# A change to a kernel

A Trainium2 kernel in raw Bass. Each change is traced through the code before it is run; then its result is given, and at the end why.

## The inputs

The reference program's inputs, by name, type and shape:

~~~text
x: float32 [2048, 128]
adj: int32 [2048, 2048]
L0_gnn_W: float32 [128, 128]
L0_gnn_b_W: float32 [128]
L0_gnn_a_vec: float32 [256]
L0_gnn_b_a: float32 [1]
L0_ffn_Wr: float32 [128, 64]
L0_ffn_br: float32 [64]
L0_ffn_W1: float32 [64, 128, 256]
L0_ffn_b1: float32 [64, 256]
L0_ffn_W2: float32 [64, 256, 128]
L0_ffn_b2: float32 [64, 128]
~~~

## The kernel

This version passes the check below. Parts that the changes do not touch are left out, as marked.

~~~python
# ... lines 1 to 7 stand in the diff
    P = 128
    N, D = x.shape
    T = N // P
    E = b2.shape[0]
    HID = w2.shape[2] * P
    HB = HID // P
    TOPK = 2
    GRP = 4
    START = [0, 4, 8, 11, 14, T]
    NG = len(START) - 1
    SIZE = [START[q + 1] - START[q] for q in range(NG)]
    SLOT = [0, GRP, 0, 3, 6]
    COUNTED = 3
# ... lines 21 to 35 stand in the diff
    EPS = 1e-5
# ... lines 37 to 42 stand in the diff
            return ctx.enter_context(nc.sbuf_tensor(name, shape, dt))
        def sem(name):
# ... lines 45 to 92 stand in the diff
        before = sb("before", [P, P], BF16)
        upto = sb("upto", [P, P], BF16)
# ... lines 95 to 104 stand in the diff
        expo = sb("expo", [P, T])
        wts = sb("wts", [P, 2 * D + E + 4])
        w_s, wt_s, wr_s = wts[:, 0:D], wts[:, D:2 * D + 1], wts[:, 2 * D + 1:2 * D + 1 + E]
        a_s, bw_c = wts[:, 2 * D + 1 + E:2 * D + 3 + E], wts[:, 2 * D + 3 + E:2 * D + 4 + E]
        a_sum = sb("a_sum", [P, 1])
        bss = sb("bss", [P, D + 1 + E])
        hbias, br_s = bss[:, 0:D + 1], bss[:, D + 1:D + 1 + E]
        b2_s = sb("b2_s", [TOPK * E, D])
# ... lines 113 to 125 left out
        hot = sb("hot", [P, TOPK, 2 * GRP, E])
        both = sb("both", [P, 2 * GRP, E], BF16)
# ... lines 128 to 130 left out
        rank = sb("rank", [P, TOPK, GRP])
        posf = sb("posf", [P, TOPK, GRP])
        pos = sb("pos", [P, T, TOPK], I32)
        gd = sb("gd", [P, GRP])
        ge = sb("ge", [P, GRP])
        gs = sb("gs", [P, GRP])
        gate = sb("gate", [P, TOPK, T])
# ... lines 138 to 146 stand in the diff
        s_pool = sem("s_pool")
        s_prep = sem("s_prep")
        s_stat = sem("s_stat")
        s_rstd = sem("s_rstd")
        s_norm = sem("s_norm")
        s_xT = sem("s_xT")
        s_xTs = sem("s_xTs")
# ... lines 154 to 160 left out
        s_z = sem("s_z")
# ... lines 162 to 165 left out
        s_lk = sem("s_lk")
# ... lines 167 to 187 left out
        s_pos = sem("s_pos")
        s_comb = sem("s_comb")
        s_pl = sem("s_pl")
        s_ct = sem("s_ct")
        s_cts = sem("s_cts")
        s_b2 = sem("s_b2")
        s_base = sem("s_base")
# ... lines 195 to 207 stand in the diff
        e_ha = sem("e_ha")
        e_hb = sem("e_hb")
        e_y = sem("e_y")
        e_acc = sem("e_acc")
        e_gated = sem("e_gated")
        e_put = sem("e_put")
        d_z = [sem(f"d_z{i}") for i in range(4)]
# ... lines 215 to 219 left out
        def hp(p, b):
            return bank[2 * (p % 2) + b][:, 0:P]
        def yp(p):
            return bank[4 + p % UY][:, 0:D]
        def xp(b):
            return bank[6 + b % 2][:, 0:P]
        def kept(q):
            return slice(SLOT[q], SLOT[q] + SIZE[q])
        def low(t):
            return low_r[:, t % 2, :]
        def load_words(engine, name, k, i0, i1):
            regs = [engine.alloc_register(f"{name}{i}") for i in range(i0, i1)]
            engine.load(regs, words[0:1, k, i0:i1])
# ... lines 233 to 240 stand in the diff
            for c in range(4):
# ... lines 242 to 260 stand in the diff
                sp.dma_start(zl[:, :, 4 * c:4 * c + 4, :], zt[:, :, 4 * c:4 * c + 4, :]).then_inc(d_z[c], 16)
            ot = out.rearrange("(t p) d -> p t d", p=P)
            for c in range(4):
                sp.wait_ge(s_f2, c + 1)
                sp.dma_start(ot[:, 4 * c:4 * c + 4, :], xs[:, 4 * c:4 * c + 4, :]).then_inc(d_out, 16)
            sp.wait_ge(d_out, 64)
        @block.gpsimd
        def _(pool):
            def link(ins, n=[0]):
                n[0] += 1
                ins.then_inc(s_pl, 1)
                pool.wait_ge(s_pl, n[0])
            def load(t):
                if t >= 4:
                    pool.wait_ge(s_pen, t - 3)
                pool.dma_start(adj_r[:, t % 4, :], adj[t * P:(t + 1) * P, :]).then_inc(d_adj[t % 4], 16)
            pool.memset(expo[:, :], -0.5)
            link(pool.memset(ident[:, :], 0.0))
            pool.affine_select(out=ident[:, :], in_=ident[:, :], compare_op=ALU.not_equal, fill=1.0,
                               base=0, pattern=[[-1, P]], channel_multiplier=1).then_inc(s_const, 1)
            pool.memset(h[:, :, D + 1:D + 2], 1.0).then_inc(s_pool, 1)
            link(pool.memset(ones[:, :], 1.0))
            pool.affine_select(out=before[:, :], in_=ones[:, :], compare_op=ALU.is_gt, fill=0.0,
                               base=0, pattern=[[1, P]], channel_multiplier=-1).then_inc(s_pool, 1)
            pool.affine_select(out=upto[:, :], in_=ones[:, :], compare_op=ALU.is_ge, fill=0.0,
                               base=0, pattern=[[1, P]], channel_multiplier=-1).then_inc(s_pool, 1)
            pool.iota(iota_i[:, :], pattern=[[1, P]], base=0, channel_multiplier=0)
            pool.iota(ids[:, :, :], pattern=[[1, T], [N, TOPK]], base=0, channel_multiplier=T)
            link(pool.iota(pidx_i[:, :], pattern=[[1, 1]], base=0, channel_multiplier=1))
            pool.tensor_copy(iota_p[:, :], iota_i[:, :])
            pool.tensor_copy(pidx[:, :], pidx_i[:, :])
# ... lines 292 to 297 left out
            def rstd_of(t):
                pool.wait_ge(s_mv2, t + 1)
                pool.tensor_scalar(ve2[:, t:t + 1], mv2[:, t, 1:2], EPS, None, ALU.add).then_inc(s_ve2, 1)
# ... lines 301 to 303 left out
                pool.tensor_scalar(nm2[:, t:t + 1], mv2[:, t, 0:1], rstd2[:, t:t + 1], -1.0, ALU.mult, ALU.mult).then_inc(s_nm2, 1)
            def counts(q):
# ... lines 306 to 308 left out
                for g in range(SIZE[q] - 1):
                    link(pool.tensor_tensor(cnt_t[:, g % 2, :], acc, b[:, g, :], ALU.add))
                    acc = cnt_t[:, g % 2, :]
                pool.tensor_tensor(cnt[:, q + 1, :], acc, b[:, SIZE[q] - 1, :], ALU.add).then_inc(s_cnt, 1)
            def place(q, t):
                pool.wait_ge(s_pos, q + 1)
                for k in range(TOPK):
                    pool.indirect_dma_start(table[:, :], bass.IndirectOffsetOnAxis(pos[:, t, k:k + 1], 0),
# ... lines 317 to 324 stand in the diff
                if s + 5 < T:
                    load(s + 5)
                for q in range(NG):
                    if s == CHOSEN[q] and q < COUNTED:
                        counts(q)
                    for j in range(SIZE[q]):
                        if s == CHOSEN[q] + 1 + (j if q == 0 else j // 2 if q == 1 else 0):
                            place(q, START[q] + j)
            pool.wait_ge(s_gidx, 1)
            pool.wait_ge(d_put, 16 * TOPK * T)
# ... lines 335 to 342 stand in the diff
            for b in range(NB):
                pairs_through = pool.value_load(rtab[:, b:b + 1], min_val=1, max_val=PAIRS)
                pool.wait_ge(e_acc, pairs_through)
                pool.nop(nofuse=True)
                pool.tensor_scalar(y_all[:, b, :], y_all[:, b, :], rows_in[:, b, GATE_COL:GATE_COL + 1], None, ALU.mult).then_inc(e_gated, 1)
                pool.wait_ge(e_gated, b + 1)
                pool.indirect_dma_start(result[:, :], bass.IndirectOffsetOnAxis(rows_in[:, b, ID_COL:ID_COL + 1].bitcast(I32), 0),
                                        y_all[:, b, :], None).then_inc(e_put, 16)
        @block.scalar
        def _(act):
            act.dma_start(wts[:, :], weights).then_inc(d_small, 16)
# ... lines 354 to 359 stand in the diff
            for b in range(4):
                act.wait_ge(s_tr, b + 1)
                act.activation(trow[:, 512 * b:512 * b + 512], bank[b][:, :], ACT.Copy, scale=-1.0).then_inc(s_trs, 1)
            def scores(t):
                if t == 0:
                    act.wait_ge(s_s8, 1)
                act.wait_ge(s_z, t + 1)
                act.activation(r8[:, t:t + 1], tneg[:, t:t + 1], ACT.Relu, bias=s8[:, t:t + 1], scale=SLOPE - 1.0).then_inc(s_rv, 1)
                act.wait_ge(s_rv, t + 1)
                act.activation(c_lo[:, t:t + 1], tneg[:, t:t + 1], ACT.Identity, bias=r8[:, t:t + 1], scale=-SLOPE).then_inc(s_lo, 1)
                act.wait_ge(s_lo, t + 1)
                act.activation(low(t), z_r[:, t % 3, :], ACT.Identity, bias=c_lo[:, t:t + 1], scale=SLOPE).then_inc(s_low, 1)
            def evac(t):
                for b in range(4):
# ... lines 374 to 376 left out
                    act.activation(pt_r[:, t % 2, CB * b:CB * b + CB, :].rearrange("p c i -> p (c i)"),
                                   bank[b][:, :], ACT.Exp, scale=-1.0).then_inc(s_ea, 1)
            def norm(t):
                act.wait_ge(s_nm2, t + 1)
                act.activation(rows_out[:, t, :, 0:D],
                               xs[:, t, :].rearrange("p (k d) -> p k d", k=1).to_broadcast([P, TOPK, D]),
                               ACT.Identity, bias=nm2[:, t:t + 1], scale=rstd2[:, t:t + 1]).then_inc(s_row, 1)
            def route_a(q):
                act.wait_ge(s_x2t, q + 1)
                n = SIZE[q] * P
                act.activation(x2T[:, 0:n], M0[:, 0:n], ACT.Copy).then_inc(s_x2s, 1)
# ... lines 388 to 399 left out
                    norm(s - 3)
                for q in range(NG):
                    if s == TURNED[q]:
                        route_a(q)
                    if s == CHOSEN[q]:
                        route_b(q)
# ... lines 406 to 423 stand in the diff
        @block.vector
        def _(dve):
            chain = [0]
            def link(ins):
                chain[0] += 1
                ins.then_inc(s_dve, 1)
                dve.wait_ge(s_dve, chain[0])
            def stats(c):
# ... lines 432 to 434 left out
                link(ins)
                for t in range(4 * c, 4 * c + 4):
                    ins = dve.bn_aggr(mv[:, t, :], st[:, t, :])
                link(ins)
                dve.tensor_scalar(ve[:, 4 * c:4 * c + 4], mv[:, 4 * c:4 * c + 4, 1], EPS, None, ALU.add).then_inc(s_stat, 1)
            def scale(c):
                dve.wait_ge(s_rstd, c + 1)
                for t in range(4 * c, 4 * c + 4):
                    ins = dve.tensor_scalar(xh[:, t, :], xs[:, t, :], mv[:, t, 0:1], rstd[:, t:t + 1], ALU.subtract, ALU.mult)
                ins.then_inc(s_norm, 1)
            def h_evac(c):
                dve.wait_ge(s_h, c + 1)
                dve.tensor_tensor(h[:, 2 * c:2 * c + 2, 0:D + 1],
                                  bank[4 + c % 4][:, 0:2 * (D + 1)].rearrange("p (t d) -> p t d", t=2),
                                  hbias[:, :].rearrange("p (t d) -> p t d", t=1).to_broadcast([P, 2, D + 1]),
# ... lines 450 to 456 stand in the diff
            scale(0)
            stats(2)
            scale(1)
            stats(3)
            dve.wait_ge(s_wa, 1)
            dve.tensor_copy(a2w[:, :], bank[4][:, 0:P])
            dve.tensor_copy(wt_s[:, D:D + 1], bank[5][:, 0:1])
            dve.tensor_tensor(hbias[:, D:D + 1], bank[6][:, 0:1], hbias[:, D:D + 1], ALU.add).then_inc(s_was, 1)
            def penalty(t):
                dve.wait_ge(d_adj[t % 4], 16 * (t // 4 + 1))
                if t >= 2:
                    dve.wait_ge(s_z, t - 1)
                dve.tensor_scalar(pen[:, t % 2, :], adj_r[:, t % 4, :], 0, PENALTY, ALU.is_le, ALU.mult).then_inc(s_pen, 1)
            def scores(t):
# ... lines 471 to 475 left out
                dve.tensor_tensor_reduce(out=z_r[:, t % 3, :], in0=pen[:, t % 2, :], in1=trow[:, :], scale=1.0,
                                         scalar=HIGHEST, op0=ALU.add, op1=ALU.min, accum_out=tneg[:, t:t + 1]).then_inc(s_z, 1)
            def leaky(t):
                dve.wait_ge(s_low, t + 1)
                z = z_r[:, t % 3, :]
                dve.scalar_tensor_tensor(z, z, tneg[:, t:t + 1], low(t), ALU.subtract, ALU.min).then_inc(s_lk, 1)
            def residual(t):
                dve.wait_ge(s_o, t + 1)
                dve.reciprocal(rinv[:, t:t + 1], OB[t % 2][:, D + 1:D + 2]).then_inc(s_ri, 1)
                dve.wait_ge(s_ri, t + 1)
                dve.scalar_tensor_tensor(xs[:, t, :], OB[t % 2][:, 0:D], rinv[:, t:t + 1], xs[:, t, :],
                                         ALU.mult, ALU.add).then_inc(s_x1, 1)
# ... lines 488 to 491 left out
            def top2(q):
                n = SIZE[q]
                dve.wait_ge(s_lgp, q + 1)
                dve.tensor_tensor(lg[:, 0:n, :], M0[:, 0:n * E].rearrange("p (g e) -> p g e", g=n),
                                  br_s[:, :].rearrange("p (g e) -> p g e", g=1).to_broadcast([P, n, E]), ALU.add).then_inc(s_lg, 1)
# ... lines 497 to 499 left out
                link(ins)
                dve.tensor_tensor(gd[:, 0:n], top8[:, 0:n, 1], top8[:, 0:n, 0], ALU.subtract).then_inc(s_gd, 1)
                for g in range(n):
                    ins = dve.max_index(idx8[:, g, :], top8[:, g, :], lg[:, g, :])
                link(ins)
                rows = slice(START[q], START[q + 1])
                link(dve.tensor_copy(idxf[:, rows, :], idx8[:, 0:n, 0:TOPK]))
                if q >= 2:
                    dve.wait_ge(s_cnt, min(q - 1, 2))
                for k in range(TOPK):
                    ins = dve.tensor_tensor(hot[:, k, kept(q), :],
                                            iota_e[:, :].rearrange("p (g e) -> p g e", g=1).to_broadcast([P, n, E]),
                                            idxf[:, rows, k:k + 1].to_broadcast([P, n, E]), ALU.is_equal)
                link(ins)
                dve.tensor_tensor(both[:, kept(q), :], hot[:, 0, kept(q), :], hot[:, 1, kept(q), :], ALU.add).then_inc(s_both, 1)
            def place(q):
# ... lines 516 to 518 left out
                link(dve.tensor_scalar(gs[:, 0:n], ge[:, 0:n], 1.0, None, ALU.add))
                link(dve.reciprocal(gate[:, 0, rows], gs[:, 0:n]))
                dve.tensor_tensor(gate[:, 1, rows], ge[:, 0:n], gate[:, 0, rows], ALU.mult).then_inc(s_gate, 1)
                dve.wait_ge(s_rk, q + 1)
                for k in range(TOPK):
                    ins = dve.tensor_tensor(rk[:, k, 0:n, :], M1[:, 0:n * E].rearrange("p (g e) -> p g e", g=n),
                                            hot[:, k, kept(q), :], ALU.mult)
                link(ins)
                link(dve.tensor_reduce(rank[:, :, 0:n], rk[:, :, 0:n, :], AX.X, ALU.add))
                link(dve.scalar_tensor_tensor(posf[:, :, 0:n], idxf[:, rows, :].rearrange("p g k -> p k g"), float(N),
                                              rank[:, :, 0:n], ALU.mult, ALU.add))
                dve.wait_ge(s_gate, q + 1)
                dve.tensor_copy(rows_out[:, rows, :, ID_COL].bitcast(I32), ids[:, rows, :])
                dve.tensor_copy(rows_out[:, rows, :, GATE_COL], gate[:, :, rows].rearrange("p k g -> p g k"))
                dve.tensor_copy(pos[:, rows, :].rearrange("p g k -> p k g"), posf[:, :, 0:n]).then_inc(s_pos, 1)
            def base(q):
                dve.wait_ge(s_b2, q + 1)
                xq = xs[:, START[q]:START[q + 1], :].rearrange("p g d -> p (g d)")
                dve.tensor_tensor(xq, xq, bank[q][:, 0:SIZE[q] * P], ALU.add).then_inc(s_base, 1)
# ... lines 538 to 548 left out
            dve.tensor_scalar(s8[:, :], h[:, :, D], 1.0 - SLOPE, None, ALU.mult).then_inc(s_s8, 1)
            scores(0)
            dve.wait_ge(s_pool, 4)
            for s in range(1, T + 5):
# ... lines 553 to 556 left out
                if 1 <= s <= T:
                    leaky(s - 1)
                if 0 <= s - 3 < T:
                    residual(s - 3)
                for q in range(NG):
                    if s == CHOSEN[q]:
# ... lines 563 to 622 stand in the diff
                    dve.wait_ge(e_acc, p)
                y = y_all[:, bass.ds(b, 1), :].rearrange("p b d -> p (b d)")
                dve.scalar_tensor_tensor(y, yp(p), mask[:, p:p + 1], y, ALU.mult, ALU.add).then_inc(e_acc, 1)
# ... lines 626 to 631 stand in the diff
                if p + 2 < PAIRS:
                    relu(p + 2)
                gather(p, block_of(dve, blocks, p))
                if p < T:
                    for k in range(TOPK):
                        ins = dve.tensor_scalar(comb[:, p, k, :], iota_e, idxf[:, p, k:k + 1], gate[:, k, p:p + 1], ALU.is_equal, ALU.mult)
                    if p == T - 1:
                        ins.then_inc(s_comb, 1)
            for q in range(NG):
                base(q)
            for c in range(4):
# ... lines 643 to 645 left out
                for k, done in enumerate((s_f1, s_f2)):
                    ct = slice(4 * c, 4 * c + 4)
                    dve.tensor_tensor(xs[:, ct, :], zl[:, k, ct, :], xs[:, ct, :], ALU.add).then_inc(done, 1)
                    dve.wait_ge(done, c + 1)
        @block.tensor
        def _(pe):
            pe.wait_ge(s_prep, 1)
            pe.matmul(bank[4][:, 0:P], w_s[:, :], a2rep[:, :], start=True, stop=True)
            pe.matmul(bank[5][:, 0:1], w_s[:, :], a_s[:, 0:1], start=True, stop=True)
            pe.matmul(bank[6][:, 0:1], bwrep[:, :], a_sum[:, :], start=True, stop=True).then_inc(s_wa, 1)
            pe.wait_ge(s_const, 1)
            def turn_x(b):
                pe.wait_ge(s_norm, b + 1)
                for c in range(CB):
                    ins = pe.transpose(bank[b][:, P * c:P * c + P], xh[:, CB * b + c, :], ident[:, :])
                ins.then_inc(s_xT, 1)
            def scores_row(b):
                pe.wait_ge(s_xTs, b + 1)
                pe.matmul(bank[b][:, :], a2w[:, :], xhT[:, 512 * b:512 * b + 512], start=True, stop=True).then_inc(s_tr, 1)
            def project(b):
                pe.wait_ge(s_xTs, b + 1)
                for c in (2 * b, 2 * b + 1):
                    if c >= 4:
                        pe.wait_ge(s_hs, c - 3)
                    for j in range(2):
                        t = 2 * c + j
                        ins = pe.matmul(bank[4 + c % 4][:, j * (D + 1):(j + 1) * (D + 1)], xhT[:, P * t:P * t + P],
# ... lines 673 to 687 left out
            def turn(t):
                pe.wait_ge(s_lk, t + 1)
                for b in range(4):
# ... lines 691 to 694 left out
                    for c in range(CB):
                        j = CB * b + c
                        ins = pe.transpose(bank[b][:, P * c:P * c + P], z_r[:, t % 3, P * j:P * j + P], ident[:, :])
                    ins.then_inc(s_pt, 1)
            def attend(t):
                if t >= 2:
                    pe.wait_ge(s_x1, t - 1)
                for j in range(T):
# ... lines 703 to 707 left out
                    ins = pe.matmul(OB[t % 2][:, 0:D + 2], pt_r[:, t % 2, j, :], h[:, j, :], start=(j == 0), stop=(j == T - 1))
                ins.then_inc(s_o, 1)
            def route_a(q):
# ... lines 711 to 713 left out
                for g in range(SIZE[q]):
                    ins = pe.transpose(M0[:, P * g:P * g + P], rows_out[:, START[q] + g, 0, 0:D], ident[:, :])
                ins.then_inc(s_x2t, 1)
            def route_b(q):
                pe.wait_ge(s_x2s, q + 1)
                for g in range(SIZE[q]):
                    ins = pe.matmul(M0[:, E * g:E * g + E], x2T[:, P * g:P * g + P], wr_s[:, :], start=True, stop=True)
# ... lines 721 to 724 left out
            def route_c(q):
# ... lines 726 to 729 left out
                for g in range(SIZE[q]):
                    rows = [(before, both[:, SLOT[q] + g, :])]
                    rows += [(ones, c) for c in earlier(q)]
                    rows += [(ones, both[:, SLOT[q] + j, :]) for j in range(g)]
                    for n, (lt, r) in enumerate(rows):
                        ins = pe.matmul(M1[:, E * g:E * g + E], lt[:, :], r, start=(n == 0), stop=(n == len(rows) - 1))
# ... lines 736 to 748 left out
                        route_b(q)
                    if s == CHOSEN[q] - 1:
                        route_c(q)
            total = earlier(NG)
            for n, c in enumerate(total):
                ins = pe.matmul(M0[0:E, 0:1], c, ones[:, 0:1], start=(n == 0), stop=(n == len(total) - 1))
# ... lines 755 to 814 stand in the diff
                pe.wait_ge(s_comb, 1)
                for g in range(SIZE[q]):
                    ins = pe.transpose(bank[q][:, P * g:P * g + P], comb[:, START[q] + g, :, :].rearrange("p k e -> p (k e)"), ident[:, :])
                ins.then_inc(s_ct, 1)
            for q in range(NG):
                pe.wait_ge(s_cts, q + 1)
                for g in range(SIZE[q]):
                    t = START[q] + g
                    ins = pe.matmul(bank[q][:, P * g:P * g + P], combT[:, P * t:P * t + P], b2_s[:, :], start=True, stop=True)
                ins.then_inc(s_b2, 1)
def kernel(**inputs):
    import numpy as np
    import concourse.bacc as bacc
# ... lines 828 to 841 stand in the diff
    arrays = {k: np.ascontiguousarray(v) for k, v in arrays.items()}
    nc = bacc.Bacc("TRN2", target_bir_lowering=False, num_devices=1)
    aps = [nc.dram_tensor(f"in_{k}", v.shape, mybir.dt.from_np(v.dtype), kind="ExternalInput").ap() for k, v in arrays.items()]
    out = nc.dram_tensor("out", a["x"].shape, mybir.dt.float32, kind="ExternalOutput").ap()
    build(nc, *aps, out)
    r = run_bass_kernel_spmd(nc, [{f"in_{k}": v for k, v in arrays.items()}], core_ids=[0])
    return r.results[0]["out"]
~~~

## The check

Each version is built for the chip and then run in the instruction-level simulator with its race detector on. The run must end, and the outputs must be finite and agree with the reference within bounds. A version can fail by a data race, a semaphore race, a deadlock, NaN or inf, wrong values, a read of memory that it has not written, or a refusal by the build. The simulator fills memory that was never written with NaN and refuses most reads of bytes that still belong to an earlier tile. The race detector takes semaphore waits and drains, with what follows from them, as order. Queue order serves between TensorE's matmuls and transposes, except in the row-tile case below; on another engine it does not order a compute instruction's write after an earlier compute instruction's read, whatever the distance. It also counts as data races, when nothing orders them, two engines on one PSUM bank and 32-partition quadrant, reads included; two matmuls from different row tiles of one tiling mode into one bank and quadrant; and two Pool instructions in which different Q7 cores both read or both write the same 16 partitions, the cores being counted from each operand's start partition. A wait on an engine's compute instruction covers its earlier compute instructions. Most reads of SBUF or PSUM bytes last written under another tensor's name are refused, padding included.

## Change 1, to the kernel above

~~~diff
--- before.py
+++ after.py
@@ -1,7 +1,7 @@
 from contextlib import ExitStack
 import concourse.bass as bass
 from concourse import mybir
-def build(nc, x, adj, weights, biases, w1b, w2, b2, out):
+def build(nc, x, adj, weights, biases, w1, b1, w2, b2, out):
     F32, BF16, I32, U32 = mybir.dt.float32, mybir.dt.bfloat16, mybir.dt.int32, mybir.dt.uint32
     ALU, ACT = mybir.AluOpType, mybir.ActivationFunctionType
     AX = mybir.AxisListType
@@ -21,15 +21,13 @@
     TURNED = [7, 11, 14, T, T + 2]
     CHOSEN = [9, 13, 15, T + 1, T + 3]
     CB = 4
-    W1W = HID + HB
     ROW = D + 2
     ID_COL, GATE_COL = D, D + 1
     NB = TOPK * N // P
-    LAST = E - 1
-    PAIRS = NB + LAST
-    UH, UY, UW, UG = 4, 2, 8, 8
+    PAIRS = NB + E - 1
+    UH, UY, UG = 4, 2, 8
+    UW, RING, LATE = 4, 48, 4
     PACK = 4
-    AHEAD = 4
     WORDS = -(-PAIRS // PACK)
     TAB = PACK * WORDS
     assert TOPK * E == P and TAB <= P and NB <= 32 and E <= 64
@@ -37,6 +35,8 @@
     SLOPE = 0.2
     PENALTY = 2.0 ** 53
     HIGHEST = 3.0e38
+    MAGIC = 1.5 * 2.0 ** 23
+    ROUND = (P - 1) / (2.0 * P)
     ctx = ExitStack()
     with ctx:
         def sb(name, shape, dt=F32):
@@ -45,48 +45,45 @@
             return ctx.enter_context(nc.semaphore(name))
         table = nc.dram_tensor("table", (E * N, ROW), I32, kind="Internal").ap()
         result = nc.dram_tensor("result", (TOPK * N, D), F32, kind="Internal").ap()
-        arena = sb("arena", [P, 12 * N + 2 * T])
+        HEAD = 8
+        arena = sb("arena", [P, HEAD * HID + 12 * N + 2 * T])
         def carver(at):
             def carve(width, *dims):
                 view = arena[:, at[0]:at[0] + width]
                 at[0] += width
                 return view
             return carve
-        carve = carver([0])
+        carve = carver([HEAD * HID])
+        trow = carve(N)
+        pen = carve(N).bitcast(BF16).rearrange("p (s n) -> p s n", s=2)
         adj_r = carve(2 * N).bitcast(BF16).rearrange("p (s n) -> p s n", s=4)
         low_r = carve(2 * N).rearrange("p (s n) -> p s n", s=2)
         z_r = carve(3 * N).rearrange("p (s n) -> p s n", s=3)
         pt_r = carve(2 * T * P).rearrange("p (s t i) -> p s t i", s=2, t=T)
-        trow = carve(N)
         h = carve(T * (D + 2)).rearrange("p (t d) -> p t d", t=T)
-        pen = carve(N).bitcast(BF16).rearrange("p (s n) -> p s n", s=2)
         carve = carver([0])
+        w1_all = carve(RING * HID)
+        w1s = w1_all.rearrange("p (e h) -> p e h", e=RING)
+        combT = w1_all[:, 0:N]
+        w1u = carve(UW * HID).rearrange("p (u h) -> p u h", u=UW)
         y_all = carve(NB * D).rearrange("p (b d) -> p b d", b=NB)
-        rows_in = carve(NB * ROW).rearrange("p (b w) -> p b w", b=NB)
         xT_all = carve(NB * P)
         hT = carve(UH * HB * P).rearrange("p (u b i) -> p u b i", u=UH, b=HB)
-        w1s = carve(UW * W1W).rearrange("p (u w) -> p u w", u=UW)
-        r_sums = carve(4 * TAB).rearrange("p (k i) -> p k i", k=4)
+        b1p = carve(HB * TAB).rearrange("p (b i) -> p b i", b=HB)
         words = carve(2 * WORDS).bitcast(I32).rearrange("p (k i) -> p k i", k=2)[0:1, :, :]
-        wsum = carve(4 * WORDS).rearrange("p (s k i) -> p s k i", s=2, k=2)[0:1, :, :, :]
-        least = carve(2 * TAB).rearrange("p (k i j) -> p k i j", k=2, j=PACK)[0:1, :, :, :]
-        blk_i, blk_s = (carve(TAB).bitcast(I32) for _ in range(2))
-        blk_f, blk, lo, hi, above, mask = (carve(TAB) for _ in range(6))
+        above, mask = (carve(TAB) for _ in range(2))
         w_later, w_here, w_done = (carve(NB)[0:E, :] for _ in range(3))
         in_block = carve(P)[0:E, :]
-        gidx_f = carve(NB)
         gidx = carve(NB).bitcast(I32)
         rtab = carve(NB).bitcast(I32)[0:1, :]
-        edge_i, edge_s = (carve(4).bitcast(I32)[0:E, :] for _ in range(2))
-        edge, edge_f, tiles, span = (carve(4)[0:E, :] for _ in range(4))
-        combT = carve(N)
         comb = carve(T * TOPK * E).rearrange("p (t k e) -> p t k e", t=T, k=TOPK)
         zl = xT_all.rearrange("p (k t d) -> p k t d", k=TOPK, t=T)
         xh, xhT = z_r[:, 1, :].rearrange("p (t d) -> p t d", t=T), z_r[:, 2, :]
         s8 = sb("s8", [P, T])
         xs = sb("xs", [P, T, D])
-        w2s = sb("w2s", [P, E, HB, D])
+        w2s = sb("w2s", [P, RING, HB, D])
         rows_out = sb("rows_out", [P, T, TOPK, ROW])
+        rows_in = rows_out[:, :, :, :].rearrange("p t k w -> p (t k) w")
         x2T = sb("x2T", [P, GRP * P])
         a2rep, bwrep, a2w = (x2T[:, k * P:(k + 1) * P] for k in range(3))
         ident = sb("ident", [P, P])
@@ -95,10 +92,25 @@
         ones = sb("ones", [P, P], BF16)
         iota_p = sb("iota_p", [P, P])
         iota_i = sb("iota_i", [P, P], I32)
-        iota_e, iota_b, iota_t = iota_p[:, 0:E], iota_p[:, 0:NB], iota_p[:, 0:TAB]
+        iota_e, iota_b = iota_p[:, 0:E], iota_p[:, 0:NB]
         ones_f = sb("ones_f", [E, P])
-        before_f = sb("before_f", [E, E])
-        upto_f = sb("upto_f", [E, E])
+        before_f = sb("before_f", [E + 1, E])
+        upto_f = sb("upto_f", [E + 1, E])
+        steps_i = sb("steps_i", [P, TAB + 2 * NB], I32)
+        steps = sb("steps", [P, TAB + 2 * NB])
+        pair_of, block_at, slot_at = steps[0:E, 0:TAB], steps[0:E, TAB:TAB + NB], steps[:, TAB + NB:TAB + 2 * NB]
+        part = sb("part", [E, P])
+        side = sb("side", [E + 1, P])
+        wide = sb("wide", [E, P])
+        radix = sb("radix", [E + 1, 2 * PACK])
+        turn_e = sb("turn_e", [E, 1])
+        edge = sb("edge", [E + 1, 1])
+        mark = sb("mark", [E, 2])
+        frac = sb("frac", [E, 1])
+        num = sb("num", [E, 3])
+        r_lo, r_hi, r_blk = (sb(f"r_{k}", [E + 1, TAB]) for k in ("lo", "hi", "blk"))
+        r_slot, r_hot = (sb(f"r_{k}", [E, TAB]) for k in ("slot", "hot"))
+        b1_s = sb("b1_s", [E, HID])
         pidx_i = sb("pidx_i", [P, 1], I32)
         pidx = sb("pidx", [P, 1])
         ids = sb("ids", [P, T, TOPK], I32)
@@ -138,9 +150,13 @@
         nm2 = sb("nm2", [P, T])
         bank = [ctx.enter_context(nc.psum_tensor(f"bank{i}", [P, 512], F32)) for i in range(8)]
         OB, M0, M1 = bank[4:6], bank[6], bank[7]
+        ends, coded, sides, b1_at = bank[0][0:E, 0:2], bank[4][0:1, 0:2 * WORDS], bank[5], bank[3][:, 0:HB * TAB]
         d_x = [sem(f"d_x{i}") for i in range(4)]
         d_small = sem("d_small")
+        d_w1 = sem("d_w1")
         d_w2 = sem("d_w2")
+        d_late1 = [sem(f"d_late1_{i}") for i in range((E - RING) // LATE)]
+        d_late2 = [sem(f"d_late2_{i}") for i in range((E - RING) // LATE)]
         d_adj = [sem(f"d_adj{i}") for i in range(4)]
         d_put = sem("d_put")
         s_const = sem("s_const")
@@ -195,13 +211,19 @@
         s_tp = sem("s_tp")
         s_tab = sem("s_tab")
         s_edge = sem("s_edge")
+        s_num = sem("s_num")
+        s_mark = sem("s_mark")
+        s_frac = sem("s_frac")
         s_where = sem("s_where")
+        s_step = sem("s_step")
+        s_b1 = sem("s_b1")
+        s_above = sem("s_above")
         s_gidx = sem("s_gidx")
         s_mask = sem("s_mask")
         s_zero = sem("s_zero")
         s_tri = sem("s_tri")
         e_g = [sem(f"e_g{i}") for i in range(UG)]
-        e_w = [sem(f"e_w{i}") for i in range(UW)]
+        e_w = sem("e_w")
         e_xt = sem("e_xt")
         e_xts = sem("e_xts")
         e_h = sem("e_h")
@@ -233,8 +255,9 @@
             return [engine.snap(r, min_val=0, max_val=(32, 64)[k] ** PACK - 1) for r in regs]
         def block_of(engine, regs, p):
             return engine.snap(regs[p // PACK] // 32 ** (p % PACK) % 32, min_val=0, max_val=NB - 1)
-        def expert_of(engine, regs, p):
-            return engine.snap(regs[p // PACK] // 64 ** (p % PACK) % 64, min_val=0, max_val=E - 1)
+        def slot_of(engine, regs, p):
+            return nc.s_assert_within(regs[p // PACK] // 64 ** (p % PACK) % 64, 0, RING - 1,
+                                      skip_runtime_bounds_check_because="slots are below RING by construction")
         @block.sync
         def _(sp):
             xt = x.rearrange("(t p) d -> p t d", p=P)
@@ -242,19 +265,22 @@
                 sp.dma_start(xs[:, 4 * c:4 * c + 4, :], xt[:, 4 * c:4 * c + 4, :]).then_inc(d_x[c], 16)
             for t in range(8, T):
                 sp.wait_ge(s_lk, t - 3)
-                e0, ne = (t - 8) * (E // 8), E // 8
+                e0, ne = (t - 8) * (RING // 8), RING // 8
                 sp.dma_start(w2s[:, e0:e0 + ne, :, :], w2[:, e0:e0 + ne, :, :]).then_inc(d_w2, 16)
-            sp.wait_ge(s_tab, 1)
-            experts = load_words(sp, "sp_e", 1, 0, UW // PACK)
-            for p in range(PAIRS):
-                if p == UW:
-                    experts += load_words(sp, "sp_e", 1, UW // PACK, WORDS)
-                if p >= UW:
-                    sp.wait_ge(e_h, p - UW + 1)
-                    sp.wait_ge(e_ha, p - UW + 1)
-                    sp.wait_ge(e_hb, p - UW + 1)
-                e = expert_of(sp, experts, p)
-                sp.dma_start(w1s[:, p % UW, :], w1b[:, bass.ds(e, 1), :].rearrange("p e w -> p (e w)")).then_inc(e_w[p % UW], 16)
+            for c in range(RING // HEAD):
+                if c == 1:
+                    sp.wait_ge(s_z, T)
+                if c == RING // HEAD - 1:
+                    sp.wait_ge(s_lk, T - 1)
+                e0 = c * HEAD
+                sp.dma_start(w1s[:, e0:e0 + HEAD, :], w1[:, e0:e0 + HEAD, :]).then_inc(d_w1, 16)
+            for c in range((E - RING) // LATE):
+                e0, u0 = RING + c * LATE, c * LATE
+                done = NB + u0 + LATE - 1
+                sp.wait_ge(e_w, done)
+                sp.dma_start(w1s[:, u0:u0 + LATE, :], w1[:, e0:e0 + LATE, :]).then_inc(d_late1[c], 16)
+                sp.wait_ge(e_y, done)
+                sp.dma_start(w2s[:, u0:u0 + LATE, :, :], w2[:, e0:e0 + LATE, :, :]).then_inc(d_late2[c], 16)
             sp.wait_ge(e_put, 16 * NB)
             zt = result.rearrange("(k p t) d -> p k t d", k=TOPK, p=P)
             for c in range(4):
@@ -317,8 +343,31 @@
                                             rows_out[:, t, k, :].bitcast(I32), None).then_inc(d_put, 16)
             load(4)
             pool.memset(ones_f[:, :], 1.0)
-            pool.tensor_copy(before_f[:, :], before[0:E, 0:E])
-            pool.tensor_copy(upto_f[:, :], upto[0:E, 0:E]).then_inc(s_tri, 1)
+            pool.tensor_copy(before_f[0:E, :], before[0:E, 0:E])
+            pool.tensor_copy(upto_f[0:E, :], upto[0:E, 0:E])
+            pool.memset(side[0:E, :], 1.0)
+            pool.memset(wide[:, :], float(P))
+            for j in range(PACK):
+                pool.memset(radix[0:E, j:j + 1], -(32.0 ** j))
+                pool.memset(radix[0:E, PACK + j:PACK + j + 1], 64.0 ** j)
+            pool.tensor_scalar(part[:, :], iota_p[0:E, :], -1.0 / P, ROUND, ALU.mult, ALU.add)
+            pool.memset(turn_e[:, :], 1.0)
+            pool.iota(steps_i[:, 0:TAB], pattern=[[1, TAB]], base=int(MAGIC), channel_multiplier=-1)
+            pool.iota(steps_i[:, TAB:TAB + NB], pattern=[[1, NB]], base=int(MAGIC), channel_multiplier=0)
+            link(pool.iota(steps_i[:, TAB + NB:TAB + 2 * NB], pattern=[[P, NB]], base=0, channel_multiplier=1))
+            pool.affine_select(out=turn_e[:, :], in_=turn_e[:, :], compare_op=ALU.not_equal, fill=1.0 - RING,
+                               base=1 - RING, pattern=[[1, 1]], channel_multiplier=1)
+            link(pool.tensor_copy(steps[:, :], steps_i[:, :]))
+            pool.memset(before_f[E:E + 1, :], 1.0)
+            pool.memset(upto_f[E:E + 1, :], 1.0)
+            pool.memset(edge[E:E + 1, :], -ROUND)
+            pool.memset(side[E:E + 1, :], -float(P))
+            for j in range(PACK):
+                pool.memset(radix[E:E + 1, j:j + 1], 32.0 ** j)
+            for into in (r_lo, r_hi, r_blk):
+                ins = pool.tensor_copy(into[E:E + 1, :], iota_p[E:E + 1, 0:TAB])
+            ins.then_inc(s_tri, 1)
+            pool.wait_ge(s_tri, 1)
             for s in range(T + 5):
                 if 0 <= s - 3 < T:
                     rstd_of(s - 3)
@@ -335,8 +384,6 @@
             for b in range(NB):
                 if b >= UG:
                     pool.wait_ge(e_g[b % UG], 16 * (b // UG))
-                if b >= AHEAD:
-                    pool.wait_ge(e_xt, b - AHEAD + 1)
                 pool.indirect_dma_start(rows_in[:, b, :].bitcast(I32), None, table[:, :],
                                         bass.IndirectOffsetOnAxis(gidx[:, b:b + 1], 0)).then_inc(e_g[b % UG], 16)
             pool.wait_ge(s_tab, 1)
@@ -354,6 +401,7 @@
             act.dma_start(bss[:, :], biases.to_broadcast([P, D + 1 + E])).then_inc(d_small, 16)
             for k in range(TOPK):
                 act.dma_start(b2_s[k * E:(k + 1) * E, :], b2).then_inc(d_small, 16)
+            act.dma_start(b1_s[:, :], b1).then_inc(d_small, 16)
             for b in range(4):
                 act.wait_ge(s_xT, b + 1)
                 act.activation(xhT[:, 512 * b:512 * b + 512], bank[b][:, :], ACT.Copy).then_inc(s_xTs, 1)
@@ -406,18 +454,35 @@
             for k in range(2):
                 act.activation(y_all[:, 16 * k:16 * k + 16, :],
                                ident[:, :].rearrange("p (b d) -> p b d", b=1).to_broadcast([P, 16, D]), ACT.Copy, scale=0.0).then_inc(s_zero, 1)
+            act.wait_ge(s_tp, 6)
+            act.activation(b1p[:, :, :], b1_at.rearrange("p (b i) -> p b i", b=HB), ACT.Copy).then_inc(s_b1, 1)
             def x_evac(b):
                 act.wait_ge(e_xt, b + 1)
                 act.activation(xT_all[:, P * b:P * b + P], xp(b), ACT.Copy).then_inc(e_xts, 1)
             def relu(p):
                 act.wait_ge(e_h, p + 1)
-                act.activation(hT[:, p % UH, 0, :], hp(p, 0), ACT.Relu, bias=w1s[:, p % UW, HID:HID + 1]).then_inc(e_ha, 1)
+                act.activation(hT[:, p % UH, 0, :], hp(p, 0), ACT.Relu, bias=b1p[:, 0, p:p + 1]).then_inc(e_ha, 1)
+            def fetch(p):
+                if RING <= p < E and (p - RING) % LATE == 0:
+                    act.wait_ge(d_late1[(p - RING) // LATE], 16)
+                if p >= UW:
+                    act.wait_ge(e_h, p - UW + 1)
+                u = slot_of(act, slots, p)
+                act.activation(w1u[:, p % UW, :], w1s[:, bass.ds(u, 1), :].rearrange("p e h -> p (e h)"), ACT.Copy).then_inc(e_w, 1)
+            act.wait_ge(d_w1, 16 * (RING // HEAD))
+            act.wait_ge(s_tab, 1)
+            slots = load_words(act, "act_u", 1, 0, WORDS)
+            for p in range(UW - 1):
+                fetch(p)
+            act.wait_ge(s_b1, 1)
             x_evac(0)
             x_evac(1)
             for p in range(PAIRS):
                 relu(p)
                 if p + 2 < NB:
                     x_evac(p + 2)
+                if p + UW - 1 < PAIRS:
+                    fetch(p + UW - 1)
             for q in range(NG):
                 act.wait_ge(s_ct, q + 1)
                 act.activation(combT[:, START[q] * P:START[q + 1] * P], bank[q][:, 0:SIZE[q] * P], ACT.Copy).then_inc(s_cts, 1)
@@ -450,7 +515,7 @@
                                   ALU.add).then_inc(s_hs, 1)
             stats(0)
             stats(1)
-            dve.wait_ge(d_small, 16 * 4)
+            dve.wait_ge(d_small, 16 * 5)
             dve.tensor_copy(a2rep[:, :], a_s[:, 1:2].to_broadcast([P, P]))
             dve.tensor_copy(bwrep[:, :], bw_c[:, 0:1].to_broadcast([P, P]))
             dve.tensor_tensor(a_sum[:, :], a_s[:, 0:1], a_s[:, 1:2], ALU.add).then_inc(s_prep, 1)
@@ -563,60 +628,44 @@
                         top2(q)
                     if s == CHOSEN[q] + 1:
                         place(q)
-            c_e, o_e, end_e = (edge[:, k:k + 1] for k in range(3))
-            n_e, p_e, pend_e, w_e = (tiles[:, k:k + 1] for k in range(4))
-            u_e = span[:, 1:2]
+            c_e, side_e, w_e = (num[:, k:k + 1] for k in range(3))
+            first_e, last_e = mark[:, 0:1], mark[:, 1:2]
+            dve.wait_ge(s_tri, 1)
             dve.wait_ge(s_tp, 1)
-            dve.tensor_copy(c_e, M0[0:E, 0:1]).then_inc(s_edge, 1)
+            dve.tensor_scalar(edge[0:E, :], M0[0:E, 0:1], 1.0 / P, None, ALU.mult).then_inc(s_edge, 1)
+            dve.tensor_copy(c_e, M0[0:E, 0:1])
+            dve.tensor_scalar(side_e, M0[0:E, 0:1], float(P), None, ALU.add)
+            dve.tensor_scalar(w_e, M0[0:E, 0:1], -1.0, float(N), ALU.mult, ALU.add).then_inc(s_num, 1)
             dve.wait_ge(s_tp, 2)
-            dve.tensor_copy(edge[:, 1:3], M0[0:E, 1:3])
-            dve.tensor_copy(edge_i[:, 0:2], M0[0:E, 1:3])
-            link(dve.tensor_scalar(edge_i[:, 2:3], M0[0:E, 2:3], float(P - 1), None, ALU.add))
-            link(dve.tensor_scalar(edge_s[:, 0:3], edge_i[:, 0:3], P.bit_length() - 1, None, ALU.arith_shift_right))
-            link(dve.tensor_copy(edge_f[:, 0:3], edge_s[:, 0:3]))
-            dve.tensor_tensor(n_e, edge_f[:, 2:3], edge_f[:, 0:1], ALU.subtract).then_inc(s_edge, 1)
-            dve.scalar_tensor_tensor(span[:, 0:1], edge_f[:, 1:2], float(-P), end_e, ALU.mult, ALU.add)
-            dve.tensor_tensor(u_e, edge_f[:, 2:3], edge_f[:, 1:2], ALU.subtract)
-            link(dve.tensor_scalar(w_e, c_e, -1.0, float(N), ALU.mult, ALU.add))
-            dve.tensor_scalar(w_later, iota_b[0:E, :], edge_f[:, 1:2], w_e, ALU.is_gt, ALU.mult)
-            dve.tensor_scalar(w_here, iota_b[0:E, :], edge_f[:, 1:2], w_e, ALU.is_equal, ALU.mult)
-            dve.tensor_scalar(w_done, iota_b[0:E, :], edge_f[:, 1:2], u_e, ALU.is_ge, ALU.mult)
-            dve.tensor_scalar(in_block, iota_p[0:E, :], span[:, 0:1], None, ALU.is_ge).then_inc(s_where, 1)
+            dve.tensor_scalar(mark[:, :], ends, MAGIC, MAGIC + NB - 1, ALU.add, ALU.min).then_inc(s_mark, 1)
+            dve.wait_ge(s_mark, 1)
+            dve.wait_ge(s_num, 1)
+            dve.scalar_tensor_tensor(frac[:, :], last_e, MAGIC, ends[:, 1:2], ALU.subtract, ALU.subtract).then_inc(s_frac, 1)
+            dve.tensor_scalar(w_later, block_at, last_e, w_e, ALU.is_gt, ALU.mult)
+            dve.tensor_scalar(w_here, block_at, last_e, w_e, ALU.is_equal, ALU.mult)
+            dve.tensor_scalar(w_done, block_at, last_e, None, ALU.is_ge)
+            dve.wait_ge(s_frac, 1)
+            dve.tensor_scalar(in_block, part[:, :], frac[:, :], None, ALU.is_le).then_inc(s_where, 1)
+            dve.tensor_scalar(r_blk[0:E, :], pair_of, last_e, None, ALU.is_gt)
+            dve.tensor_scalar(r_slot[:, :], pair_of, last_e, turn_e[:, :], ALU.is_gt, ALU.mult).then_inc(s_step, 1)
+            dve.wait_ge(s_step, 1)
+            dve.tensor_scalar(r_lo[0:E, :], pair_of, last_e, side_e, ALU.is_gt, ALU.mult)
+            dve.tensor_scalar(r_hi[0:E, :], pair_of, first_e, c_e, ALU.is_ge, ALU.mult)
+            dve.scalar_tensor_tensor(r_hot[:, :], pair_of, first_e, r_blk[0:E, :], ALU.is_ge, ALU.subtract).then_inc(s_step, 1)
             dve.wait_ge(s_tp, 3)
-            link(dve.tensor_copy(tiles[:, 1:3], M0[0:E, 3:5]))
-            dve.tensor_scalar(r_sums[0:E, 0, :], iota_t[0:E, :], pend_e, c_e, ALU.is_ge, ALU.mult)
-            dve.tensor_scalar(r_sums[0:E, 1, :], iota_t[0:E, :], p_e, c_e, ALU.is_ge, ALU.mult)
-            dve.tensor_scalar(r_sums[0:E, 2, :], iota_t[0:E, :], pend_e, n_e, ALU.is_ge, ALU.mult)
-            dve.tensor_scalar(r_sums[0:E, 3, :], iota_t[0:E, :], pend_e, None, ALU.is_ge).then_inc(s_edge, 1)
+            dve.tensor_tensor(gidx, M1[:, 0:NB], slot_at, ALU.add).then_inc(s_gidx, 1)
+            dve.scalar_tensor_tensor(rtab, iota_b[0:1, :], 1.0, M1[0:1, NB:2 * NB], ALU.add, ALU.add)
             dve.wait_ge(s_tp, 4)
-            link(dve.scalar_tensor_tensor(gidx_f, iota_b, float(P), M1[:, 0:NB], ALU.mult, ALU.add))
-            dve.scalar_tensor_tensor(rtab, iota_b[0:1, :], 1.0, M1[0:1, NB:2 * NB], ALU.add, ALU.add)
-            dve.tensor_scalar(gidx, gidx_f, pidx[:, :], None, ALU.add).then_inc(s_gidx, 1)
+            dve.tensor_copy(words, coded.rearrange("p (k i) -> p k i", k=2)).then_inc(s_tab, 1)
             dve.wait_ge(s_tp, 5)
-            o_p, end_p, first_p, e_p = (bank[0][:, k * TAB:(k + 1) * TAB] for k in range(4))
-            dve.tensor_copy(blk_i, o_p)
-            dve.tensor_scalar(least[:, 1, :, :], e_p[0:1, :].rearrange("p (i j) -> p i j", j=PACK), float(E - 1), None, ALU.min)
-            link(dve.tensor_tensor(blk_f, iota_t, first_p, ALU.subtract))
-            link(dve.tensor_scalar(blk_s, blk_i, P.bit_length() - 1, None, ALU.arith_shift_right))
-            link(dve.tensor_tensor(blk, blk_s, blk_f, ALU.add))
-            link(dve.tensor_scalar(least[:, 0, :, :], blk[0:1, :].rearrange("p (i j) -> p i j", j=PACK), float(NB - 1), None, ALU.min))
-            top = [least[:, k, :, PACK - 1] for k in range(2)]
-            for j in range(PACK - 2, -1, -1):
-                for k, radix in enumerate((32.0, 64.0)):
-                    into = wsum[:, j % 2, k, :] if j else words[:, k, :]
-                    ins = dve.scalar_tensor_tensor(into, top[k], radix, least[:, k, :, j], ALU.mult, ALU.add)
-                    top[k] = into
-                if j:
-                    link(ins)
-            ins.then_inc(s_tab, 1)
-            dve.scalar_tensor_tensor(lo, blk, float(-P), o_p, ALU.mult, ALU.add)
-            link(dve.scalar_tensor_tensor(hi, blk, float(-P), end_p, ALU.mult, ALU.add))
-            link(dve.tensor_scalar(above, lo, pidx[:, :], None, ALU.is_le))
+            lo, hi = (sides[:, k * P:k * P + TAB] for k in range(2))
+            dve.tensor_scalar(above, lo, pidx[:, :], None, ALU.is_le).then_inc(s_above, 1)
+            dve.wait_ge(s_above, 1)
             dve.scalar_tensor_tensor(mask, hi, pidx[:, :], above, ALU.is_gt, ALU.mult).then_inc(s_mask, 1)
             dve.wait_ge(s_mask, 1)
             def relu(p):
                 dve.wait_ge(e_h, p + 1)
-                dve.tensor_scalar(hT[:, p % UH, 1, :], hp(p, 1), w1s[:, p % UW, HID + 1:HID + 2], 0.0, ALU.add, ALU.max).then_inc(e_hb, 1)
+                dve.tensor_scalar(hT[:, p % UH, 1, :], hp(p, 1), b1p[:, 1, p:p + 1], 0.0, ALU.add, ALU.max).then_inc(e_hb, 1)
             def gather(p, b):
                 dve.wait_ge(e_y, p + 1)
                 if p:
@@ -626,6 +675,7 @@
             dve.wait_ge(s_zero, 2)
             dve.wait_ge(s_tab, 1)
             blocks = load_words(dve, "dve_b", 0, 0, WORDS)
+            dve.wait_ge(s_b1, 1)
             relu(0)
             relu(1)
             for p in range(PAIRS):
@@ -755,60 +805,72 @@
             ins.then_inc(s_tp, 1)
             pe.wait_ge(s_tri, 1)
             pe.wait_ge(s_edge, 1)
-            pe.matmul(M0[0:E, 1:2], before_f[:, :], edge[:, 0:1], start=True, stop=True)
-            pe.matmul(M0[0:E, 2:3], upto_f[:, :], edge[:, 0:1], start=True, stop=True).then_inc(s_tp, 1)
-            pe.wait_ge(s_edge, 2)
-            pe.matmul(M0[0:E, 3:4], before_f[:, :], tiles[:, 0:1], start=True, stop=True)
-            pe.matmul(M0[0:E, 4:5], upto_f[:, :], tiles[:, 0:1], start=True, stop=True).then_inc(s_tp, 1)
+            pe.matmul(ends[:, 0:1], before_f[:, :], edge[:, :], start=True, stop=True)
+            pe.matmul(ends[:, 1:2], upto_f[:, :], edge[:, :], start=True, stop=True).then_inc(s_tp, 1)
             pe.wait_ge(s_where, 1)
             pe.matmul(M1[:, 0:NB], ones_f[:, :], w_later, start=True, stop=False)
             pe.matmul(M1[:, 0:NB], in_block, w_here, start=False, stop=True)
-            pe.matmul(M1[:, NB:2 * NB], ones_f[:, :], w_done, start=True, stop=True).then_inc(s_tp, 1)
-            pe.wait_ge(s_edge, 3)
-            pe.matmul(bank[0][:, 0:4 * TAB], ones_f[:, :], r_sums[0:E, :, :].rearrange("e k i -> e (k i)"), start=True, stop=True).then_inc(s_tp, 1)
+            pe.matmul(M1[0:1, NB:2 * NB], ones_f[0:E - 1, 0:1], w_done[0:E - 1, :], start=True, stop=True).then_inc(s_tp, 1)
+            pe.wait_ge(s_step, 1)
+            for j in range(PACK):
+                pe.matmul(coded[:, 0:WORDS], radix[:, j:j + 1], r_blk[:, j:TAB:PACK], start=(j == 0), stop=(j == PACK - 1))
+            for j in range(PACK):
+                ins = pe.matmul(coded[:, WORDS:2 * WORDS], radix[0:E, PACK + j:PACK + j + 1], r_slot[:, j:TAB:PACK],
+                                start=(j == 0), stop=(j == PACK - 1))
+            ins.then_inc(s_tp, 1)
+            pe.wait_ge(s_step, 2)
+            pe.matmul(sides[:, 0:TAB], side[:, :], r_lo[:, :], start=True, stop=True)
+            pe.matmul(sides[:, P:P + TAB], side[:, :], r_hi[:, :], start=True, stop=False)
+            pe.matmul(sides[:, P:P + TAB], wide[:, :], r_blk[0:E, :], start=False, stop=True).then_inc(s_tp, 1)
+            for b in range(HB):
+                ins = pe.matmul(b1_at[:, b * TAB:(b + 1) * TAB], b1_s[:, b * P:(b + 1) * P], r_hot[:, :], start=True, stop=True)
+            ins.then_inc(s_tp, 1)
             def take(b):
                 pe.wait_ge(e_g[b % UG], 16 * (b // UG + 1))
                 if b >= 2:
                     pe.wait_ge(e_xts, b - 1)
                 pe.transpose(xp(b), rows_in[:, b, 0:D], ident[:, :]).then_inc(e_xt, 1)
             def up(p):
-                pe.wait_ge(e_w[p % UW], 16 * (p // UW + 1))
+                pe.wait_ge(e_w, p + 1)
                 pe.wait_ge(e_xts, min(p, NB - 1) + 1)
                 if p >= 2:
                     pe.wait_ge(e_ha, p - 1)
                     pe.wait_ge(e_hb, p - 1)
                 column = block_of(pe, blocks, p) * P
                 for b in range(HB):
-                    ins = pe.matmul(hp(p, b), w1s[:, p % UW, P * b:P * b + P], xT_all[:, bass.ds(column, P)], start=True, stop=True)
+                    ins = pe.matmul(hp(p, b), w1u[:, p % UW, P * b:P * b + P], xT_all[:, bass.ds(column, P)], start=True, stop=True)
                 ins.then_inc(e_h, 1)
             def down(p):
-                e = expert_of(pe, experts, p)
+                if RING <= p < E and (p - RING) % LATE == 0:
+                    pe.wait_ge(d_late2[(p - RING) // LATE], 16)
+                u = slot_of(pe, slots, p)
                 pe.wait_ge(e_ha, p + 1)
                 pe.wait_ge(e_hb, p + 1)
                 if p >= UY:
                     pe.wait_ge(e_acc, p - UY + 1)
                 for b in range(HB):
-                    ins = pe.matmul(yp(p), hT[:, p % UH, b, :], w2s[:, bass.ds(e, 1), b, :].rearrange("p e d -> p (e d)"),
+                    ins = pe.matmul(yp(p), hT[:, p % UH, b, :], w2s[:, bass.ds(u, 1), b, :].rearrange("p e d -> p (e d)"),
                                     start=(b == 0), stop=(b == HB - 1))
                 ins.then_inc(e_y, 1)
             pe.wait_ge(d_w2, 16 * 8)
             pe.wait_ge(s_tab, 1)
-            pe.wait_ge(s_mask, 1)
             HALF = WORDS // 2
             blocks = load_words(pe, "pe_b", 0, 0, WORDS)
-            experts = load_words(pe, "pe_e", 1, 0, HALF)
+            slots = load_words(pe, "pe_u", 1, 0, HALF)
             take(0)
             take(1)
             up(0)
             take(2)
             up(1)
+            pe.wait_ge(s_mask, 1)
+            pe.wait_ge(s_b1, 1)
             for p in range(PAIRS):
                 if p + 3 < NB:
                     take(p + 3)
+                if p == PACK * HALF:
+                    slots += load_words(pe, "pe_u", 1, HALF, WORDS)
                 if p + 2 < PAIRS:
                     up(p + 2)
-                if p == PACK * HALF:
-                    experts += load_words(pe, "pe_e", 1, HALF, WORDS)
                 down(p)
             pe.wait_ge(e_acc, PAIRS)
             for q in range(NG):
@@ -828,14 +890,14 @@
     from concourse.bass_utils import run_bass_kernel_spmd
     a = {k: np.asarray(v) for k, v in inputs.items()}
     e, d, hid = a["L0_ffn_W1"].shape
-    b1 = a["L0_ffn_b1"].reshape(e, hid // 128, 128).transpose(0, 2, 1)
     w, av = a["L0_gnn_W"], a["L0_gnn_a_vec"].reshape(2, d)
     arrays = {
         "x": a["x"],
         "adj": a["adj"],
         "weights": np.concatenate([w, w.T, np.zeros((d, 1), w.dtype), a["L0_ffn_Wr"], av.T, a["L0_gnn_b_W"][:, None]], axis=1),
         "biases": np.concatenate([a["L0_gnn_b_W"], a["L0_gnn_b_a"], a["L0_ffn_br"]])[None, :],
-        "w1b": np.concatenate([a["L0_ffn_W1"], b1], axis=2).transpose(1, 0, 2),
+        "w1": a["L0_ffn_W1"].transpose(1, 0, 2),
+        "b1": a["L0_ffn_b1"],
         "w2": a["L0_ffn_W2"].reshape(e, hid // 128, 128, d).transpose(2, 0, 1, 3),
         "b2": a["L0_ffn_b2"],
     }
~~~

### Trace

1. Hunks in order, with P=128, N=2048, T=16, D=128, E=64, HID=256, HB=2 (`TOPK * E == P`, the w1 and w2 shapes).
 - Signature and constants: w1 and b1 split; RING=48, LATE=4, UW=4, MAGIC, ROUND. NB=32, PAIRS=95, WORDS=24, TAB=96.
 - Arena: HEAD*HID=2048 more floats, both carvings redrawn; `rows_in` becomes a view of `rows_out`; `w2s` holds 48 experts.
 - New constant tensors, semaphores, and bank views `ends` (0), `coded` (4), `sides` (5), `b1_at` (3).
 - SP: six w1 chunks, then four late pairs of loads.
 - Pool: constants, partition-64 rows, and the AHEAD wait removed.
 - ACT: b1 load, b1p evacuation, `fetch`.
 - DVE and PE: table arithmetic rewritten. Host: arrays renamed.

2. Arena, first life, in floats: trow 2048-4096, pen to 6144, adj to 10240, low to 14336, z to 20480, pt to 24576, h to 26656. The size is 2048+24576+32=26656, an exact fit. Second life: w1s 0-12288, w1u to 13312, y_all to 17408, xT_all to 21504, hT to 22528, b1p to 22720, words to 22768, above/mask to 22960, w_* to 23056, in_block to 23184, gidx and rtab to 23248, comb to 25296. It fits. Per partition the arena grows 8 KiB, w2s shrinks 16 KiB, and the new tensors take about 6 KiB, so the total falls.

3. Do the w1 chunks land on live bytes? Chunk 0 is the free head. Chunks 1 to 4 cover trow, pen and adj behind `sp.wait_ge(s_z, T)`; the 16th score follows every penalty, which waited for its adj load. Chunk 5 is 10240-12288, low slot 0, last read by leaky(14); `sp.wait_ge(s_lk, T - 1)` is 15, exactly leaky(14). Closed.

4. Is w1u or y_all written too early? w1u is in low slot 1, read by leaky(15); `fetch` follows `act.wait_ge(s_tab, 1)`, which DVE raises later. The y_all zeroing covers part of low slot 1, z0 and part of z1. On ACT it follows evac(15), whose transposes come from turn(15), which has `pe.wait_ge(s_lk, t + 1)`=16. The inner wait of evac is left out, but evac has to follow s_pt to read the bank. The pt1 and h tenants (b1p, words, masks, comb) are written after `s_tp`, which PE raises after attend(15). Closed.

5. Rounding. Edge rows are c/128, and row 64 is -127/256. So `ends` = o/128 - 127/256, exact in fp32. With remainder f the fraction runs from -0.496 (f=0) to +0.496 (f=127), and adding 1.5*2^23 rounds to floor(o/128)+MAGIC. The clamp at MAGIC+31 handles o=4096. `frac` is -f/128+ROUND, and `part <= frac` gives i>=f; in the clamped case f=128, so none qualifies. gidx = 128b+i + the sum of (N-c_e) over finished experts, which is the table row. Right.

6. Pairs. Expert e covers p=e+first_e to e+last_e, and first_{e+1}=last_e, so pairs are contiguous up to 63+31=94. `r_blk` counts passed experts. coded block words sum 32^j*(p-passed); the pad p=95 gives 95-64=31. `rtab` is b+1+#{e<63: last_e<=b}, from 1 up to 95. Slot: turn_e is 1 except -47 at e=47 (`base=1 - RING`), so expert 48 maps to 0 and 63 to 15. The largest slot word stays below 64^4=2^24, exact in fp32.

7. Masks and bias. sides: lo is sum(c+128) over passed minus 128p, which is o-128*blk; hi adds c through the current expert and 128*passed through `wide`. `r_hot` is one-hot, so b1_at is the pair's bias column; the PSUM region is 192 floats of bank 3. Every DVE operation has at most one PSUM tensor input. Accumulations run one group at a time per bank. K=65 and K=64 operands start at partition 0, so both use row tile position 0.

8. Late slots: can a load overwrite a needed expert? Expert e's last pair is at most e+31. For c=0, done=32+0+3=35 and expert 3 ends by pair 34: `e_w` 35 covers fetch(34), and `e_y` 35 covers down(34). Expert 48 is first used at p>=48, where fetch and down wait on d_late1[0] and d_late2[0]. For c=3, done=47 covers expert 15's last pair 46; fetch(60) waits. No overwrite, and no early use.

9. Deadlock and w1u reuse. ACT trip p does relu(p), x_evac(p+2), fetch(p+3). PE trip p does take(p+3), up(p+2), down(p). fetch(p+3) needs e_h>=p, raised in an earlier trip; up(p+2) needs fetch(p+2), issued in ACT trip p-1, and x_evac(p+2), which needs take(p+2) of PE trip p-1. At start, ACT gives fetch 0-2 before x_evac(0); PE gives take(0), take(1), up(0), take(2), up(1). At ACT trip 45 fetch(48) needs SP's load after e_w=35, long past; c=1 also needs e_y=35, reached in PE trip 34. At the end fetch stops at 94. w1u slot p%4 is rewritten after up(p-4). No cycle.

10. PSUM banks. ends (0), M1 (7) and coded (4) are read by DVE before s_tab, and take, up and down follow it on PE. sides (5) is released by `pe.wait_ge(s_mask, 1)` before down. b1_at (3): up(1) writes bank 3, but its `e_w` 2 comes from ACT behind the b1p copy. PE's first writes to banks 4 and 5 follow s_edge, hence residual(15). Closed.

11. Pool across cores. Rows at partition 64 start there, so core 0 serves them, whereas a full-width operand uses core 4. `link(pool.tensor_copy(steps...))` drains the earlier work before the first such memset, and `pool.wait_ge(s_tri, 1)` after the last separates what follows. Within the group all start at 64. Closed. One read stays open: `part` takes iota_p after lines 292 to 297, which are left out. Same partitions go to the same core, in whose order the GPSIMD reference puts successive instructions; whether a wait also stands there is not visible.

12. rows_in over rows_out: 16*2=32 blocks of 130. The gathers follow `pool.wait_ge(d_put, 16 * TOPK * T)` and s_gidx, hence every scatter and routing transpose. The name is the same tensor, and removing the AHEAD wait frees nothing it protected, since each block has its own place. Gather b reuses e_g[b%8] only after its earlier count.

13. combT lies over w1 slots 0-7. ACT writes it after s_ct, which follows PE's e_acc and all e_w waits, so fetch reads are ordered; the late loads into those slots were awaited by fetch(48) and fetch(52). d_small now counts five loads, matching `16 * 5`; b1_s reaches PE through DVE's later s_edge.

14. Weighing: no fault follows from the printed lines. The riskiest new access is the late w1 load over ring slots, closed by `done = NB + u0 + LATE - 1` with `sp.wait_ge(e_w, done)`. The remaining risk is the iota_p read and the builder's handling of `s_assert_within`. The forecast is that it passes.

Verdict before the run: it passes the check (chance of passing: 80 in 100).

### Result

The version passed the check. It also gave the right result on a Trainium2 chip.

## Why change 1 passed

A near version failed with a data race:

~~~text
RaceCondition: Serialization hazard (Pool instruction with Q7 core 0 writing SBUF partitions 64-79 then Pool instruction with Q7 core 4 writing SBUF partitions 64-79): the earlier instruction is Pool instruction #51 and engine Pool is only synchronized with Pool instructions through #25 when the current instruction issues; two Q7 cores both reading, or both writing, the same 16 SBUF partitions at the same time can corrupt data and hang the Pool engine (seen on trn2 hardware). Make the Pool engine wait for the earlier instruction's completion before it issues the current one.
Earlier instruction:
[cut]
~~~

From that version to this one (the hunks that bear on the fault; 5 others are left out):

~~~diff
--- before.py
+++ after.py
@@ -344,26 +345,28 @@
             pool.memset(ones_f[:, :], 1.0)
             pool.tensor_copy(before_f[0:E, :], before[0:E, 0:E])
-            pool.memset(before_f[E:E + 1, :], 1.0)
             pool.tensor_copy(upto_f[0:E, :], upto[0:E, 0:E])
-            pool.memset(upto_f[E:E + 1, :], 1.0)
-            pool.memset(edge[E:E + 1, :], -ROUND)
             pool.memset(side[0:E, :], 1.0)
-            pool.memset(side[E:E + 1, :], -float(P))
             pool.memset(wide[:, :], float(P))
             for j in range(PACK):
                 pool.memset(radix[0:E, j:j + 1], -(32.0 ** j))
+                pool.memset(radix[0:E, PACK + j:PACK + j + 1], 64.0 ** j)
+            pool.tensor_scalar(part[:, :], iota_p[0:E, :], -1.0 / P, ROUND, ALU.mult, ALU.add)
+            pool.memset(turn_e[:, :], 1.0)
+            pool.iota(steps_i[:, 0:TAB], pattern=[[1, TAB]], base=int(MAGIC), channel_multiplier=-1)
+            pool.iota(steps_i[:, TAB:TAB + NB], pattern=[[1, NB]], base=int(MAGIC), channel_multiplier=0)
+            link(pool.iota(steps_i[:, TAB + NB:TAB + 2 * NB], pattern=[[P, NB]], base=0, channel_multiplier=1))
+            pool.affine_select(out=turn_e[:, :], in_=turn_e[:, :], compare_op=ALU.not_equal, fill=1.0 - RING,
+                               base=1 - RING, pattern=[[1, 1]], channel_multiplier=1)
+            link(pool.tensor_copy(steps[:, :], steps_i[:, :]))
+            pool.memset(before_f[E:E + 1, :], 1.0)
+            pool.memset(upto_f[E:E + 1, :], 1.0)
+            pool.memset(edge[E:E + 1, :], -ROUND)
+            pool.memset(side[E:E + 1, :], -float(P))
+            for j in range(PACK):
                 pool.memset(radix[E:E + 1, j:j + 1], 32.0 ** j)
-                pool.memset(radix[0:E, PACK + j:PACK + j + 1], 64.0 ** j)
             for into in (r_lo, r_hi, r_blk):
-                pool.tensor_copy(into[E:E + 1, :], iota_p[E:E + 1, 0:TAB])
-            pool.tensor_scalar(part[:, :], iota_p[0:E, :], -1.0 / P, ROUND, ALU.mult, ALU.add)
-            pool.iota(steps_i[0:E, 0:TAB], pattern=[[1, TAB]], base=int(MAGIC), channel_multiplier=-1)
-            pool.iota(steps_i[0:E, TAB:TAB + NB], pattern=[[1, NB]], base=int(MAGIC), channel_multiplier=0)
-            link(pool.iota(steps_i[:, TAB + NB:TAB + 2 * NB], pattern=[[P, NB]], base=0, channel_multiplier=1))
-            pool.tensor_copy(steps[0:E, 0:TAB + NB], steps_i[0:E, 0:TAB + NB])
-            pool.tensor_copy(slot_at, steps_i[:, TAB + NB:TAB + 2 * NB])
-            link(pool.memset(turn_e[:, :], 1.0))
-            pool.affine_select(out=turn_e[:, :], in_=turn_e[:, :], compare_op=ALU.not_equal, fill=1.0 - RING,
-                               base=1 - RING, pattern=[[1, 1]], channel_multiplier=1).then_inc(s_tri, 1)
+                ins = pool.tensor_copy(into[E:E + 1, :], iota_p[E:E + 1, 0:TAB])
+            ins.then_inc(s_tri, 1)
+            pool.wait_ge(s_tri, 1)
             for s in range(T + 5):
                 if 0 <= s - 3 < T:
~~~

The place most easily broken is the Pool code that fills row 64 of `before_f`, `upto_f`, `edge`, `side`, `radix`, `r_lo`, `r_hi` and `r_blk`. By the check's counting, an operand starting at partition `E` (64) is served by core 0, while in an operand starting at 0 partitions 64-79 belong to core 4. The check's rule, repeated in the message, forbids two cores both writing, or both reading, those partitions without a wait.

The near version mixed row-64 writes such as `pool.memset(before_f[E:E + 1, :], 1.0)` with the later full-width `link(pool.iota(steps_i[:, TAB + NB:TAB + 2 * NB]...`, with no Pool wait between. The message names core 0 then core 4 writing 64-79, with Pool synchronized only through #25 although the earlier instruction is #51. By the printed lines the pair is a row-64 fill and that iota, the first full-width write after the fills; the cut message does not print it.

This version does all full-width work first and drains it with `link(pool.tensor_copy(steps[:, :], steps_i[:, :]))`. Only then come the row-64 fills, all on core 0, and `pool.wait_ge(s_tri, 1)` on the last of them holds back the full-width work of the later loop. Both waits are needed, one on each side of the group.

The trace in hindsight. The forecast was right. Step 11 decided it: it counts the cores from the start partition and closes the group with the link before and the `s_tri` wait after, the two lines the near version lacked. Step 14 nevertheless names the late w1 load as the riskiest access, which the near run does not bear on.

Recounted: 26656 floats fill the arena exactly; the last pair is 63+31=94; `done` is 35 for the first late group and 47 for the last; 5 loads reach `d_small`.

The pass settles for the simulator the open `iota_p` read, which rested on left-out lines, and the build's acceptance of `s_assert_within`. Step 4's evac wait was also unseen. The right result on the chip is separate evidence.

To carry over. When Pool instructions write rows starting at a partition such as 64 beside full-width Pool instructions, count the Q7 cores from each operand's start and look for a completion wait both before and after that group.
